# A change to a kernel

A Trainium2 kernel in raw Bass. Each change is traced through the code before it is run; then its result is given, and at the end why.

## The inputs

From the reference program:

~~~python
kernel_name = 'mk_early_fusion_d1_tok_img256_08f12c'
~~~

The reference program's inputs, by name, type and shape:

~~~text
x: float32 [8, 1, 224, 224]
txt: float32 [8, 77, 256]
L0_tok_W: float32 [256, 49]
L0_tok_b: float32 [256]
L0_tok_pos: float32 [1, 1024, 256]
L0_attn_Wq: float32 [256, 256]
L0_attn_bq: float32 [256]
L0_attn_Wk: float32 [256, 256]
L0_attn_bk: float32 [256]
L0_attn_Wv: float32 [256, 256]
L0_attn_bv: float32 [256]
L0_attn_Wo: float32 [256, 256]
L0_attn_bo: float32 [256]
L0_ffn_Wr: float32 [256, 8]
L0_ffn_br: float32 [8]
L0_ffn_W1: float32 [8, 256, 512]
L0_ffn_b1: float32 [8, 512]
L0_ffn_W2: float32 [8, 512, 256]
L0_ffn_b2: float32 [8, 256]
L0_ffn_gamma: float32 [256]
L0_ffn_beta: float32 [256]
~~~

## The kernel

This version passes the check below. Parts that the changes do not touch are left out, as marked.

~~~python
from contextlib import ExitStack
import concourse.bass as bass
from concourse import mybir
F32 = mybir.dt.float32
F32R = mybir.dt.float32r
U32 = mybir.dt.uint32
I32 = mybir.dt.int32
ALU = mybir.AluOpType
ACT = mybir.ActivationFunctionType
AX_X = mybir.AxisListType.X
AX_XY = mybir.AxisListType.XY
P = 128
NB = 8
IMG, PATCH = 224, 7
SIDE = IMG // PATCH
NIMG = SIDE * SIDE
PD = PATCH * PATCH
NTXT = 77
S = NIMG + NTXT
D = 256
DH = D // P
NE, F = 8, 512
FQ = F // P
TOPK = 2
NT = (S + P - 1) // P
TC = 3
NC = NT // TC
# ... lines 28 to 37 left out
NIT = NIMG // P
NF = TOPK * FQ
NPG = 2 * SIDE // 4
GPI = SIDE // 4
def build(nc, x, txt, Wt, bt, pos, Wq, bq, Wk, bk, Wv, bv, Wo, bo, Wr, br, W1, b1, W2, b2, gamma, beta, out):
    with ExitStack() as ctx:
# ... lines 44 to 57 left out
        route_w = sb("route_w", [P, NB * TOPK])
        route_i = sb("route_i", [1, NB * TOPK], I32)
# ... lines 60 to 93 left out
        posb = sb("posb", [P, NIT, D], F32, ph)
        wtT = sb("wtT", [PD, D], F32, ph)
        pst = sb("pst", [PD, CW], F32, ph)
        st1 = sb("st1", [P, TC, 6], F32, ph)
        mv1 = sb("mv1", [P, TC, 2], F32, ph)
# ... lines 99 to 115 left out
        diag_w = sb("diag_w", [NB, NB, TOPK], F32, ff)
# ... lines 117 to 121 left out
        h_hi = sb("h_hi", [P, TOPK * FQ, CW], F32R, ff)
        h_lo = sb("h_lo", [P, TOPK * FQ, CW], F32R, ff)
        w1_hi = sb("w1_hi", [P, TOPK, DH, F], F32R, ff)
        w1_lo = sb("w1_lo", [P, TOPK, DH, F], F32R, ff)
        w2_hi = sb("w2_hi", [P, TOPK, FQ, D], F32R, ff)
        w2_lo = sb("w2_lo", [P, TOPK, FQ, D], F32R, ff)
        w1_raw = sb("w1_raw", [P, TOPK, DH, F], F32, ff)
        w2_raw = sb("w2_raw", [P, TOPK, FQ, D], F32, ff)
        b2_raw = sb("b2_raw", [P, TOPK, D], F32, ff)
        b1_sb = sb("b1_sb", [P, NB * TOPK * FQ], F32, ff)
        b1_cur = sb("b1_cur", [P, NF], F32, ff)
        w_cur = sb("w_cur", [P, TOPK], F32, ff)
# ... lines 134 to 137 left out
        yb = sb("yb", [P, TC, D], F32, ff)
# ... lines 139 to 142 left out
        rs3 = sb("rs3", [P, TC], F32, ff)
        ff.close()
        ps = ctx.enter_context(nc.psum_tensor("ps", [P, 8, 512], F32))
        scores = ps[:, 0:3, 0:SW]
        T0, T1, T2, AUX, OB = 3, 4, 5, 6, 7
        TB = (T0, T1, T2)
# ... lines 149 to 168 left out
        h_ready = sem("h_ready")
        h_done = sem("h_done")
        st1_done = sem("st1_done")
        mv1_done = sem("mv1_done")
# ... lines 173 to 178 left out
        xt_lo = sem("xt_lo")
        xt_copied = sem("xt_copied")
# ... lines 181 to 200 left out
        o_done = sem("o_done")
# ... lines 202 to 214 left out
        b1_in = sem("b1_in")
# ... lines 216 to 220 left out
        cur_done = sem("cur_done")
# ... lines 222 to 227 left out
        x2b_ready = sem("x2b_ready")
# ... lines 229 to 235 left out
        y_ready = sem("y_ready")
        y_done = sem("y_done")
# ... lines 238 to 243 left out
        out_ready = sem("out_ready")
# ... lines 245 to 254 left out
        def nrows(c, j):
            return LASTR if c == NC - 1 and j == TC - 1 else P
        def nxt(b, c):
            return (b + 1, 0) if c == NC - 1 else (b, c + 1)
        def wait_apart(eng, counter, value):
            eng.wait_ge(counter, value)
            eng.sem_inc(waits_apart, 1)
        def z_at(t, r):
            return Z[0:r, bass.ds(t, 1), :].rearrange("p o d -> p (o d)")
        def v_at(V, b, t, r):
            return V[0:r, bass.ds((b % 2) * NT + t, 1), :].rearrange("p o d -> p (o d)")
        def patches(b, lo=0, n=NIMG):
            first = b * NT + NIT // 2
            return Z[0:PD, bass.ds(first, NIT // 2), :].rearrange("p t d -> p (t d)")[:, lo:lo + n]
        def xT_at(X, b, h, lo, n):
            return X[:, bass.ds(b % 2, 1), h, lo:lo + n].rearrange("p o n -> p (o n)")
        def xt_psum(bank, r):
            return ps[:, bank, 0:DH * P].rearrange("p (h t) -> p h t", h=DH)[:, :, 0:r]
# ... lines 273 to 283 left out
        def _(sp):
            for g in range(2):
                sp.dma_start(img[:, g, :], x[4 * g:4 * g + 4, 0].rearrange("b (i r) w -> (b i) (r w)", r=PATCH)
                             ).then_inc(ld_img, 16)
            for w_dram, w_sb in ((Wq, wq_sb), (Wk, wk_sb), (Wv, wv_sb), (Wo, wo_sb)):
                sp.dma_start(w_sb[:], w_dram.rearrange("(h p) d -> p h d", p=P)).then_inc(ld_w, 16)
            sp.dma_start(wt_sb[:], Wt.rearrange("(h p) k -> p h k", p=P)).then_inc(ld_w, 16)
            with nc.allow_non_contiguous_dma("three bias vectors laid on partitions, once"):
                for n, b_dram in enumerate((bq, bk, bv)):
                    sp.dma_start(bcol[:, n, :], b_dram.rearrange("(h p) -> p h", p=P)).then_inc(ld_w, 16)
            sp.dma_start(bt_row[:], bt.partition_broadcast(P)).then_inc(ld_w, 16)
            sp.dma_start(v_bias[:, D:D + 1], bq[0:1].partition_broadcast(P)).then_inc(ld_w, 16)
            sp.dma_start(v_bias[:, D + 1:D + 2], bk[0:1].partition_broadcast(P)).then_inc(ld_w, 16)
            sp.dma_start(posb[:], pos[0].rearrange("(t p) d -> p t d", p=P)).then_inc(ld_w, 16)
            sp.dma_start(Z[0:NTXT, :, :].rearrange("p (b t) d -> p b t d", t=NT)[:, :, NT - 1, :],
                         txt.rearrange("b p d -> p b d")).then_inc(ld_txt, 16)
            sp.dma_start(bo_row[:], bo.partition_broadcast(P)).then_inc(ld_rows, 16)
            sp.dma_start(br_row[:], br.partition_broadcast(NB)).then_inc(ld_rows, 16)
            sp.dma_start(wr_sb[:], Wr.rearrange("(h p) e -> p h e", p=P)).then_inc(ld_rows, 16)
            sp.wait_ge(r_v, 16)
            sp.dma_start(route_i[:], top_i[:, 0:TOPK].bitcast(I32)).then_inc(r_idx, 16)
            sp.wait_ge(r_idx, 16)
            def load_experts(b):
                for k in range(TOPK):
                    e = sp.value_load(route_i[0:1, bass.ds(b * TOPK + k, 1)], min_val=0, max_val=NE - 1)
                    sp.dma_start(w1_raw[:, k], W1[bass.ds(e, 1)].rearrange("o (h p) f -> p (o h) f", p=P)
                                 ).then_inc(w1_in, 16)
                    with nc.allow_non_contiguous_dma("an expert's bias laid on partitions"):
                        sp.dma_start(b1_sb[:, bass.ds((b * TOPK + k) * FQ, FQ)],
                                     b1[bass.ds(e, 1)].rearrange("o (q p) -> p (o q)", p=P)).then_inc(b1_in, 16)
                    sp.dma_start(w2_raw[:, k], W2[bass.ds(e, 1)].rearrange("o (q p) d -> p (o q) d", p=P)
                                 ).then_inc(w2_in, 16)
                    sp.dma_start(b2_raw[:, k], b2[bass.ds(e, 1)].rearrange("o d -> (o d)").partition_broadcast(P)
                                 ).then_inc(b2_in, 16)
            sp.dma_start(gamma_row[:], gamma.partition_broadcast(P)).then_inc(ld_ffn, 16)
            sp.dma_start(beta_row[:], beta.partition_broadcast(P)).then_inc(ld_ffn, 16)
            load_experts(0)
            def store(b, c, has_next):
                if c == 0 and has_next:
                    sp.wait_ge(w1_lod, b + 1)
                    sp.wait_ge(w2_lod, b + 1)
                    sp.wait_ge(b2_done, b + 1)
# ... lines 326 to 332 stand in the diff
            for j in range(TC):
                sp.wait_ge(stored[j], 16 * (1 + NB * NC))
        @block.gpsimd
        def _(pool):
            pool.memset(ones[:], 1.0).then_inc(c_zero, 1)
            pool.memset(half_neg[:], -0.5).then_inc(c_zero, 1)
            pool.memset(probs[:, S:], 0.0).then_inc(c_zero, 1)
            pool.memset(mv1[:], 0.0).then_inc(c_zero, 1)
# ... lines 341 to 348 left out
            def ln1_and_bo(b, c):
                t = b * NT + c * TC
                wait_apart(pool, mv1_done, t + TC)
                pool.tensor_scalar(ve1[:], mv1[:, :, 1], EPS, None, ALU.add).then_inc(ve1_done, 1)
                pool.wait_ge(ve1_done, b * NC + c + 1)
                pool.tensor_tensor(rs1[:], ve1[:], half_neg[:], ALU.pow).then_inc(rs1_done, 1)
                for j in range(TC):
                    r = nrows(c, j)
                    wait_apart(pool, xn_ready, t + j + 1)
                    pool.tensor_tensor(z_at(t + j, r), z_at(t + j, r), bo_row[0:r, :], ALU.add).then_inc(zb_ready, 1)
            def ln2_sum(b, c, j):
                r = nrows(c, j)
# ... lines 361 to 363 left out
                pool.tensor_scalar(ve2[0:r, j:j + 1], mv2[0:r, j, 1:2], EPS, None, ALU.add).then_inc(ve2_done, 1)
# ... lines 365 to 370 left out
                pool.tensor_copy(rstd2[0:r, bass.ds(t, 1)], rs2[0:r, j:j + 1]).then_inc(kept2, 1)
                wait_apart(pool, nmr2_done, t + 1)
                pool.tensor_copy(nmr2[0:r, bass.ds(t, 1)], nm2[0:r, j:j + 1]).then_inc(kept2, 1)
                pool.tensor_scalar(x2t[0:r, :], zs[0:r, k, :], rs2[0:r, j:j + 1], nm2[0:r, j:j + 1],
                                   ALU.mult, ALU.add).then_inc(x2_done, 1)
                wait_apart(pool, x2_done, 2 + t + 1)
                a = acc[0:r, bass.ds(b, 1), :].rearrange("p o d -> p (o d)")
                pool.tensor_tensor(a, a, x2t[0:r, :], ALU.add).then_inc(acc_done, 1)
# ... lines 379 to 382 left out
            def body(b, c, has_next):
                if has_next:
# ... lines 385 to 387 left out
                ln2_sum(b, c, 2)
            batches(pool, body)
            def add_beta(b, c):
                t = b * NT + c * TC
                for j in range(TC):
# ... lines 393 to 407 stand in the diff
                t = b * NT + c * TC
                more = has_next or c < NC - 1
                if more:
                    add_beta(*nxt(b, c))
                for j in range(TC):
                    r = nrows(c, j)
                    wait_apart(pool, mv3_done, t + j + 1)
                    pool.tensor_scalar(ve3[0:r, j:j + 1], mv3[0:r, j, 1:2], EPS, None, ALU.add).then_inc(ve3_done, 1)
# ... lines 416 to 428 stand in the diff
            act.wait_ge(ld_img, 32)
            act.activation(*image_views(1), ACT.Copy).then_inc(im_act, 1)
            for g in range(1, NPG, 2):
                act.wait_ge(pt_ready, g + 1)
                for dst, src in patch_views(g):
                    ins = act.activation(dst, src, ACT.Copy)
                ins.then_inc(pt_odd, 1)
            def stage_patches(b, c):
                n = width(c) - NTXT if c == NC - 1 else CW
                act.activation(pst[:, 0:n], patches(b, c * CW, n), ACT.Copy).then_inc(pst_ready, 1)
            def split_xt(b, c, j, bank):
                r = nrows(c, j)
                act.wait_ge(xt_ready, b * NT + c * TC + j + 1)
                act.activation(xs_hi[:, :, j * P:j * P + r], xt_psum(bank, r), ACT.Copy).then_inc(xt_hi, 1)
            def split_v(b, c, j):
                r = nrows(c, j)
                wait_apart(act, v_f, b * NT + c * TC + j + 1)
                act.activation(v_at(V_hi, b, c * TC + j, r), vf[0:r, j % 2, 0:D], ACT.Copy).then_inc(v_hi, 1)
            def split_g(b, c):
                w = width(c)
                for h, bank in ((0, T2), (1, AUX)):
                    act.wait_ge(g_ready, DH * (b * NC + c) + h + 1)
                    act.activation(G_hi[:, h, 0:w], ps[:, bank, 0:w], ACT.Identity, bias=g_bias[:, h:h + 1]
                                   ).then_inc(g_hi, 1)
            def exp_tile(b, c, j):
                r = nrows(c, j)
# ... lines 455 to 460 left out
            for c in range(NC):
                if c:
                    act.wait_ge(h_ready, c * TC)
                stage_patches(0, c)
                if c:
                    act.wait_ge(xt_copied, 2 * c)
                for j, bank in ((0, AUX), (1, T0), (2, T1)):
                    split_xt(0, c, j, bank)
                for j in range(TC):
                    split_v(0, c, j)
            split_g(0, 0)
            act.wait_ge(c_zero, 9)
            exp_tile(0, 0, 0)
            def body(b, c, has_next):
                t = b * NT + c * TC
                more = has_next or c < NC - 1
                if has_next:
                    wait_apart(act, h_ready, (b + 1) * NIT + c * TC)
                    stage_patches(b + 1, c)
                for j in range(TC):
                    for u in range(NC):
# ... lines 482 to 500 stand in the diff
                        split_v(b + 1, c, 1)
                        split_v(b + 1, c, 2)
            batches(act, body)
            for n, (need, dst, src, w) in enumerate(((4, 1, 0, NE), (12, 4, 3, NE), (17, 7, 6, TOPK))):
                act.wait_ge(r_v, need)
                act.activation(small[:, dst, 0:w], small[:, src, 0:w], ACT.Exp, bias=small[:, 9 + n, 0:1],
                               accum_out=small[:, 9 + n, 1:2]).then_inc(r_a, 1)
            def split_w1(b):
                act.wait_ge(w1_in, 16 * TOPK * (b + 1))
                act.activation(w1_hi[:].rearrange("p a b c -> p (a b c)"), w1_raw[:].rearrange("p a b c -> p (a b c)"),
                               ACT.Copy).then_inc(w1_hid, 1)
            def split_w2(b):
                act.wait_ge(w2_in, 16 * TOPK * (b + 1))
                for k in range(TOPK):
                    act.activation(w2_hi[:, k].rearrange("p a b -> p (a b)"), w2_raw[:, k].rearrange("p a b -> p (a b)"),
                                   ACT.Copy, scale=w_cur[:, k:k + 1]).then_inc(w2_hid, 1)
            def split_xf(b, c, h):
                w = width(c)
                act.wait_ge(xf_ready, DH * (b * NC + c) + h + 1)
                act.activation(xf_hi[:, h, 0:w], ps[:, XB, 0:w], ACT.Copy).then_inc(xf_hid, 1)
            act.wait_ge(r_v, 22)
            split_xf(0, 0, 0)
            split_xf(0, 0, 1)
            split_w1(0)
            def ffn(b, c, has_next):
# ... lines 526 to 534 stand in the diff
                    act.wait_ge(h_lod, n + f + 1)
                    act.activation(gel[:, f % 4, 0:w], ps[:, f % 4, 0:w], ACT.Gelu,
# ... lines 537 to 546 stand in the diff
        def _(dve):
            dve.wait_ge(ld_img, 32)
            dve.tensor_copy(*image_views(0)).then_inc(im_dve, 1)
            for g in range(0, NPG, 2):
                dve.wait_ge(pt_ready, g + 1)
# ... lines 552 to 581 left out
            dve.wait_ge(su_pe, 6)
            link(dve.tensor_copy(v_bias[:, 0:D], ps[:, 4, 0:D]))
            link(dve.tensor_copy(v_bias[:, D + 2:D + 3], ps[:, 4, D:D + 1]))
            link(dve.memset(v_bias[:, D + 3:VW], 0.0))
            dve.tensor_tensor(posb[:], posb[:], bt_row[:].unsqueeze(1).to_broadcast([P, NIT, D]), ALU.add
# ... lines 587 to 603 stand in the diff
                for j in range(TC):
                    r = nrows(c, j)
                    dve.tensor_scalar(xn[0:r, j, :], z_at(t + j, r), mv1[0:r, j, 0:1], rs1[0:r, j:j + 1],
                                      ALU.subtract, ALU.mult).then_inc(xn_ready, 1)
            def low_xt(b, c, j, bank):
                r = nrows(c, j)
                s = slice(j * P, j * P + r)
                dve.wait_ge(xt_hi, b * NT + c * TC + j + 1)
                dve.tensor_tensor(xs_lo[:, :, s], xt_psum(bank, r), xs_hi[:, :, s].bitcast(F32), ALU.subtract
                                  ).then_inc(xt_lo, 1)
            def copy_xT(b, c):
                n = width(c)
                dve.wait_ge(xt_lo, b * NT + c * TC + TC)
                for src, dst in ((xs_hi, xT_hi), (xs_lo, xT_lo)):
                    dve.tensor_copy(dst[:, bass.ds(b % 2, 1), :, c * CW:c * CW + n].rearrange("p o h n -> p (o h) n"),
                                    src[:, :, 0:n]).then_inc(xt_copied, 1)
            def value_sum(b, c, j, bank):
                r = nrows(c, j)
                t = b * NT + c * TC + j
                used = 3 * (t if j == 0 else t - 1)
                if type(used) is not int or used > 0:
                    dve.wait_ge(v_info, used)
                dve.wait_ge(v_ready, t + 1)
                dve.tensor_tensor(vf[0:r, j % 2, :], ps[0:r, bank, 0:VW], v_bias[0:r, :], ALU.add).then_inc(v_f, 1)
            def low_v(b, c, j):
                t = b * NT + c * TC + j
                r = nrows(c, j)
                dve.wait_ge(v_hi, t + 1)
                dve.tensor_tensor(v_at(V_lo, b, c * TC + j, r), vf[0:r, j % 2, 0:D], v_at(V_hi, b, c * TC + j, r).bitcast(F32),
                                  ALU.subtract).then_inc(v_lo, 1)
                qz = q_zero[0:r, j % 2:j % 2 + 1]
                dve.tensor_scalar(qz, vf[0:r, j % 2, D:D + 1], 0.0, None, ALU.not_equal).then_inc(v_info, 1)
                dve.tensor_copy(c_row[0:r, bass.ds(t, 1)], vf[0:r, j % 2, D + 2:D + 3]).then_inc(v_info, 1)
                dve.wait_ge(v_info, 3 * t + 2)
                dve.tensor_scalar(mask[0:r, bass.ds(t, 1)], vf[0:r, j % 2, D + 1:D + 2], 0.0, qz, ALU.not_equal, ALU.mult
                                  ).then_inc(v_info, 1)
            def low_g(b, c):
                w = width(c)
                for h, bank in ((0, T2), (1, AUX)):
                    dve.wait_ge(g_hi, DH * (b * NC + c) + h + 1)
                    dve.scalar_tensor_tensor(out=G_lo[:, h, 0:w], in0=ps[:, bank, 0:w], scalar=g_bias[:, h:h + 1],
                                             in1=G_hi[:, h, 0:w].bitcast(F32), op0=ALU.add, op1=ALU.subtract
                                             ).then_inc(g_lo, 1)
            def shift(b, c, j):
                t = b * NT + c * TC + j
                r = nrows(c, j)
                cr = c_row[0:r, bass.ds(t, 1)]
                dve.wait_ge(v_info, 3 * (t + 1))
                dve.wait_ge(s_ready, t + 1)
                dve.reduce_max(smax[0:r, j, 0:1], scores[0:r], AX_XY).then_inc(max_done, 1)
                dve.wait_ge(max_done, t + 1)
                dve.tensor_tensor(smax[0:r, j, 1:2], smax[0:r, j, 0:1], cr, ALU.add).then_inc(full_max, 1)
# ... lines 656 to 669 stand in the diff
                dve.wait_ge(x2_done, 2 + t - (T > 0))
                dve.wait_ge(o_ready, t + 1)
                dve.scalar_tensor_tensor(out=zs[0:r, T % 2, :], in0=ps[0:r, OB, 0:D], scalar=smax[0:r, j, 5:6],
                                         in1=z_at(t, r), op0=ALU.mult, op1=ALU.add).then_inc(o_done, 1)
                dve.wait_ge(o_done, t + 1)
                dve.bn_stats(st2[0:r, j, :], zs[0:r, T % 2, :]).then_inc(st2_done, 1)
                dve.tensor_copy(z_at(t, r), zs[0:r, T % 2, :]).then_inc(z_back, 1)
# ... lines 677 to 684 stand in the diff
                copy_xT(0, c)
                value_sum(0, c, 0, T2)
                value_sum(0, c, 1, AUX)
                low_v(0, c, 0)
                value_sum(0, c, 2, T0)
                low_v(0, c, 1)
                low_v(0, c, 2)
            low_g(0, 0)
            shift(0, 0, 0)
            def body(b, c, has_next):
# ... lines 695 to 732 stand in the diff
                rstep[0] += 1
                ins.then_inc(r_v, 1)
                dve.wait_ge(r_v, rstep[0])
            sm = lambda i: small[:, i, :]
            dve.wait_ge(r_pe, 1)
# ... lines 738 to 740 left out
            rlink(dve.tensor_tensor(sm(0), ps[0:NB, 1, 0:NE], br_row[:], ALU.add))
# ... lines 742 to 761 left out
            rlink(dve.tensor_scalar(small[:, 14, 0:TOPK], small[:, 7, 0:TOPK], small[:, 11, 3:4], None, ALU.mult))
            for k in range(TOPK):
                rlink(dve.tensor_scalar(diag_w[:, :, k], ident[0:NB, 0:NB], small[:, 14, k:k + 1], None, ALU.mult))
            dve.wait_ge(r_pe, 4)
            rlink(dve.tensor_copy(route_w[:], ps[:, 3, 0:NB * TOPK]))
            def low_w1(b):
                dve.wait_ge(w1_hid, b + 1)
# ... lines 769 to 774 stand in the diff
                    v = "p a b -> p (a b)"
                    ins = dve.scalar_tensor_tensor(
                        out=w2_lo[:, k].rearrange(v), in0=w2_raw[:, k].rearrange(v),
                        scalar=route_w[:, bass.ds(b * TOPK + k, 1)], in1=w2_hi[:, k].rearrange(v).bitcast(F32),
                        op0=ALU.mult, op1=ALU.subtract)
                ins.then_inc(w2_lod, 1)
            def sum_b2(b):
                dve.wait_ge(b2_in, 16 * TOPK * (b + 1))
                dve.tensor_scalar(b2_sum[:], b2_raw[:, 0, :], route_w[:, bass.ds(b * TOPK, 1)], None, ALU.mult
                                  ).then_inc(b2_half, 1)
                dve.wait_ge(b2_half, b + 1)
                dve.scalar_tensor_tensor(out=b2_sum[:], in0=b2_raw[:, 1, :], scalar=route_w[:, bass.ds(b * TOPK + 1, 1)],
                                         in1=b2_sum[:], op0=ALU.mult, op1=ALU.add).then_inc(b2_done, 1)
            def low_xf(b, c, h):
                w = width(c)
                dve.wait_ge(xf_hid, DH * (b * NC + c) + h + 1)
                dve.tensor_tensor(xf_lo[:, h, 0:w], ps[:, XB, 0:w], xf_hi[:, h, 0:w].bitcast(F32), ALU.subtract
                                  ).then_inc(xf_lod, 1)
            def ln3(b, c, j):
# ... lines 794 to 799 stand in the diff
                dve.bn_stats(st3[0:r, j, :], yb[0:r, j, :]).then_inc(st3_done, 1)
                wait_apart(dve, st3_done, t + 1)
                dve.bn_aggr(mv3[0:r, j, :], st3[0:r, j, :]).then_inc(mv3_done, 1)
            def norm3(b, c, j):
                t = b * NT + c * TC + j
                r = nrows(c, j)
                dve.wait_ge(rs3_done, t + 1)
                dve.tensor_scalar(yb[0:r, j, :], yb[0:r, j, :], mv3[0:r, j, 0:1], rs3[0:r, j:j + 1],
                                  ALU.subtract, ALU.mult).then_inc(nrm_done, 1)
                dve.wait_ge(nrm_done, t + 1)
                dve.tensor_tensor(yb[0:r, j, :], yb[0:r, j, :], gamma_row[0:r, :], ALU.mult).then_inc(gam_done, 1)
# ... lines 811 to 817 stand in the diff
            for j in range(TC):
                dve.tensor_scalar(x2s[:, j, :], z_at(j, P), rstd2[:, j:j + 1], nmr2[:, j:j + 1], ALU.mult, ALU.add
                                  ).then_inc(x2s_ready, 1)
            dve.wait_ge(ld_ffn, 32)
# ... lines 822 to 827 stand in the diff
            def ffn(b, c, has_next):
                n = NF * (b * NC + c)
                w = width(c)
                more = has_next or c < NC - 1
                for f in range(NF + 1):
                    if f < NF:
                        dve.wait_ge(gelu_done, n + f + 1)
                        dve.tensor_copy(h_hi[:, f, 0:w], gel[:, f % 4, 0:w]).then_inc(h_hid, 1)
                    if f:
                        g = f - 1
                        dve.wait_ge(h_hid, n + g + 1)
                        dve.tensor_tensor(h_lo[:, g, 0:w], gel[:, g % 4, 0:w], h_hi[:, g, 0:w].bitcast(F32),
# ... lines 840 to 853 stand in the diff
                ln3(b, c, 1)
                norm3(b, c, 0)
                ln3(b, c, 2)
                norm3(b, c, 1)
                norm3(b, c, 2)
            batches(dve, ffn)
        @block.tensor
        def _(pe):
# ... lines 862 to 880 left out
            for hd in range(DH):
                for he in range(DH):
                    m = pe.matmul(ps[:, 6, hd * D:(hd + 1) * D], wq_sb[:, he, hd * P:(hd + 1) * P], wk_sb[:, he, :],
# ... lines 884 to 886 left out
            for hd in range(DH):
                for he in range(DH):
                    m = pe.matmul(ps[:, 7, hd * D:(hd + 1) * D], wv_sb[:, he, hd * P:(hd + 1) * P], woT[:, he, :],
# ... lines 890 to 892 left out
            for hd in range(DH):
                d = slice(hd * P, (hd + 1) * P)
                pe.matmul(ps[:, 5, hd * 4:hd * 4 + 1], wq_sb[:, 0, d], ident[:, 0:1], start=True, stop=True)
                pe.matmul(ps[:, 5, hd * 4 + 1:hd * 4 + 2], wk_sb[:, 0, d], ident[:, 0:1], start=True, stop=True)
                for he in range(DH):
                    pe.matmul(ps[:, 5, hd * 4 + 2:hd * 4 + 3], wq_sb[:, he, d], bcol[:, 1, he:he + 1],
                              start=(he == 0), stop=(he == DH - 1))
                for he in range(DH):
                    m = pe.matmul(ps[:, 5, 16 + hd:17 + hd], wk_sb[:, he, d], bcol[:, 0, he:he + 1],
# ... lines 902 to 918 left out
            def embed(c, j, bank):
                m = pe.matmul(ps[:, bank, 0:D], pst[:, j * P:(j + 1) * P], wtT[:], start=True, stop=True)
                m.then_inc(h_ready, 1)
            def turn_xn(b, c, j, bank):
                r = nrows(c, j)
                pe.wait_ge(xn_ready, b * NT + c * TC + j + 1)
                for h in range(DH):
                    m = pe.transpose(ps[:, bank, h * P:h * P + r], xn[0:r, j, h * P:(h + 1) * P], ident[0:r, 0:r])
                m.then_inc(xt_ready, 1)
            def values(b, c, j, bank):
                r = nrows(c, j)
                pe.wait_ge(xt_lo, b * NT + c * TC + j + 1)
# ... lines 931 to 940 stand in the diff
                r = nrows(c, j)
                pe.wait_ge(g_lo, DH * (b * NC + c + 1))
                if c == 0 and j == 0:
                    pe.wait_ge(xt_copied, 2 * NC * (b + 1))
                s = slice(j * P, j * P + r)
# ... lines 946 to 949 left out
            def turn_probs(b, c, j, before):
                t = b * NT + c * TC + j
                r = nrows(c, j)
# ... lines 953 to 957 left out
                        kt = u * TC + k
                        m = pe.transpose(ps[:, TB[u], k * P:k * P + r], probs[0:r, kt * P:(kt + 1) * P], ident[0:r, 0:r])
                    m.then_inc(t_ready, 1)
            def attend(b, c, j):
                t = b * NT + c * TC + j
# ... lines 963 to 968 stand in the diff
                    for kt in range(u * TC, (u + 1) * TC):
                        kr = LASTR if kt == NT - 1 else P
                        for PT, V in ((PT_hi, V_hi), (PT_hi, V_lo), (PT_lo, V_hi)):
                            m = pe.matmul(ps[0:r, OB, 0:D], PT[0:kr, kt, 0:r], v_at(V, b, kt, kr),
                                          start=(n == 0), stop=(n == 3 * NT - 1))
                            n += 1
                m.then_inc(o_ready, 1)
            for c in range(NC):
# ... lines 977 to 979 left out
                for j, bank in ((0, AUX), (1, T0), (2, T1)):
                    if c * TC + j < NIT:
                        embed(c, j, bank)
                for j, bank in ((0, AUX), (1, T0), (2, T1)):
                    turn_xn(0, c, j, bank)
                for j, bank in ((0, T2), (1, AUX), (2, T0)):
                    if j:
                        pe.wait_ge(xt_lo, c * TC + j)
                    values(0, c, j, bank)
            pe.wait_ge(v_f, NT)
            queries(0, 0)
            scores_of(0, 0, 0)
            def body(b, c, has_next):
                t = b * NT + c * TC
                more = has_next or c < NC - 1
                pn = (b + 1) * NT + c * TC if has_next else NB * NT
                hn = (b + 1) * NIT + c * TC
                m = b * NC + c
                bn, cn = nxt(b, c)
                turn_probs(b, c, 0, [[(v_f, pn - 1)], [(v_f, pn)], []])
                scores_of(b, c, 1)
                if has_next:
                    pe.wait_ge(pst_ready, (b + 1) * NC + c + 1)
                    embed(c, 0, AUX)
                    pe.wait_ge(t_lo, NC * t + 1)
                    embed(c, 1, T0)
                    if c < NC - 1:
# ... lines 1007 to 1026 stand in the diff
                    values(b + 1, c, 0, AUX)
                turn_probs(b, c, 2, [[(xt_lo, pn + 2)], [(xt_lo, pn + 3)], [(g_lo, DH * (m + 1) + 1)]]
                           if has_next else [[], [], [(g_lo, DH * (m + 1) + 1)] if more else []])
                if more:
                    scores_of(bn, cn, 0)
                if has_next:
                    pe.wait_ge(t_lo, NC * (t + 2) + 1)
                    values(b + 1, c, 1, T0)
                    pe.wait_ge(t_lo, NC * (t + 2) + 2)
                    values(b + 1, c, 2, T1)
# ... lines 1037 to 1051 left out
            pe.matmul(ps[:, 3, 0:NB * TOPK], ones[0:NB, :], diag_w[:].rearrange("p b k -> p (b k)"),
                      start=True, stop=True).then_inc(r_pe, 1)
            def turn_x2(b, c, h):
                m = b * NC + c
                pe.wait_ge(x2s_ready, TC * (m + 1))
                for j in range(TC):
                    r = nrows(c, j)
# ... lines 1059 to 1063 left out
            def ffn(b, c, has_next):
                m = b * NC + c
                n = NF * m
                t = b * NT + c * TC
                w = width(c) + width(c) % 2
                more = has_next or c < NC - 1
# ... lines 1070 to 1072 left out
                for f in range(NF):
# ... lines 1074 to 1079 left out
                if more:
                    turn_x2(*nxt(b, c), 0)
                if c == 0:
                    pe.wait_ge(w2_lod, b + 1)
                for j in range(TC):
                    r = nrows(c, j)
                    pe.wait_ge(y_done, t + j + 1)
                    i = 0
                    for f in range(NF):
# ... lines 1089 to 1091 left out
                        for H, W in ((h_hi, w2_hi), (h_hi, w2_lo), (h_lo, w2_hi)):
                            ins = pe.matmul(ps[0:r, Y0 + j, 0:D], H[:, f, j * P:j * P + r], W[:, k, q, :],
                                            start=(i == 0), stop=(i == 3 * NF - 1))
                            i += 1
                    ins.then_inc(y_ready, 1)
                    if j == 0 and more:
                        pe.wait_ge(xf_lod, DH * (m + 1) + 1)
                        turn_x2(*nxt(b, c), 1)
# ... lines 1100 to 1117 left out
~~~

## The check

Each version is built for the chip and then run in the instruction-level simulator with its race detector on. The run must end, and the outputs must be finite and agree with the reference within bounds. A version can fail by a data race, a semaphore race, a deadlock, NaN or inf, wrong values, a read of memory that it has not written, or a refusal by the build. The simulator fills memory that was never written with NaN and refuses most reads of bytes that still belong to an earlier tile. The race detector takes semaphore waits and drains, with what follows from them, as order. Queue order serves between TensorE's matmuls and transposes, except in the row-tile case below; on another engine it does not order a compute instruction's write after an earlier compute instruction's read, whatever the distance. It also counts as data races, when nothing orders them, two engines on one PSUM bank and 32-partition quadrant, reads included; two matmuls from different row tiles of one tiling mode into one bank and quadrant; and two Pool instructions in which different Q7 cores both read or both write the same 16 partitions, the cores being counted from each operand's start partition. A wait on an engine's compute instruction covers its earlier compute instructions. Most reads of SBUF or PSUM bytes last written under another tensor's name are refused, padding included.

## Change 1, to the kernel above

~~~diff
--- before.py
+++ after.py
@@ -326,7 +326,7 @@
                     load_experts(b + 1)
                 for j in range(TC):
                     r = nrows(c, j)
-                    sp.wait_ge(out_ready, b * NT + c * TC + j + 1)
+                    sp.wait_ge(out_ready, TC + b * NT + c * TC + j + 1)
                     sp.dma_start(out[bass.ds(b, 1), c * CW + j * P:c * CW + j * P + r, :].rearrange("o p d -> (o p) d"),
                                  ob[0:r, j, :]).then_inc(stored[j], 16)
             batches(sp, store)
@@ -393,15 +393,16 @@
                     r = nrows(c, j)
                     wait_apart(pool, x2s_ready, t + j + 1)
                     pool.tensor_tensor(z_at(t + j, r), z_at(t + j, r), beta_row[0:r, :], ALU.add).then_inc(zbeta, 1)
-            def make_x2b(b, c):
+            def make_x2b(b, c, tiles=range(TC)):
                 wait_apart(pool, b2_done, b + 1)
-                for j in range(TC):
+                for j in tiles:
                     r = nrows(c, j)
                     pool.tensor_tensor(x2b[0:r, j, :], x2s[0:r, j, :], b2_sum[0:r, :], ALU.add
                                        ).then_inc(x2b_ready, 1)
             pool.wait_ge(ld_ffn, 32)
             for j in range(TC):
                 pool.memset(ve3[:, j:j + 1], 1.0).then_inc(stored[j], 16)
+            pool.memset(rs3[:], 0.0).then_inc(out_ready, TC)
             add_beta(0, 0)
             make_x2b(0, 0)
             def ffn(b, c, has_next):
@@ -416,13 +417,13 @@
                     pool.wait_ge(ve3_done, t + j + 1)
                     pool.tensor_tensor(rs3[0:r, j:j + 1], ve3[0:r, j:j + 1], half_neg[0:r, 0:1], ALU.pow
                                        ).then_inc(rs3_done, 1)
+                    if more:
+                        make_x2b(*nxt(b, c), [j])
                 for j in range(TC):
                     r = nrows(c, j)
                     pool.wait_ge(gam_done, t + j + 1)
                     wait_apart(pool, stored[j], 16 * (b * NC + c + 1))
                     pool.tensor_tensor(ob[0:r, j, :], yb[0:r, j, :], z_at(t + j, r), ALU.add).then_inc(out_ready, 1)
-                if more:
-                    make_x2b(*nxt(b, c))
             batches(pool, ffn)
         @block.scalar
         def _(act):
@@ -482,19 +483,19 @@
                         act.wait_ge(t_ready, NC * (t + j) + u + 1)
                         act.activation(PT_hi[:, TC * u:TC * (u + 1), :].rearrange("p a b -> p (a b)"),
                                        ps[:, TB[u], 0:CW], ACT.Copy).then_inc(t_hi, 1)
+                    if j == 1:
+                        if has_next:
+                            act.wait_ge(xt_copied, 2 * ((b + 1) * NC + c))
+                            split_xt(b + 1, c, 0, AUX)
+                            split_xt(b + 1, c, 1, T0)
+                            split_xt(b + 1, c, 2, T1)
+                        if more:
+                            split_g(*nxt(b, c))
                     if j < TC - 1:
                         exp_tile(b, c, j + 1)
                     elif more:
                         exp_tile(*nxt(b, c), 0)
-                    if j == 0 and has_next:
-                        act.wait_ge(xt_copied, 2 * ((b + 1) * NC + c))
-                        split_xt(b + 1, c, 0, AUX)
                     if j == 1:
-                        if has_next:
-                            split_xt(b + 1, c, 1, T0)
-                            split_xt(b + 1, c, 2, T1)
-                        if more:
-                            split_g(*nxt(b, c))
                         if has_next:
                             split_v(b + 1, c, 0)
                     if j == 2 and has_next:
@@ -526,9 +527,6 @@
                 n = NF * (b * NC + c)
                 w = width(c)
                 if c == 0:
-                    wait_apart(act, b1_in, 16 * TOPK * (b + 1))
-                    act.activation(b1_cur[:], b1_sb[:, bass.ds(b * NF, NF)], ACT.Copy).then_inc(cur_done, 1)
-                    act.activation(w_cur[:], route_w[:, bass.ds(b * TOPK, TOPK)], ACT.Copy).then_inc(cur_done, 1)
                     act.wait_ge(cur_done, 2 * (b + 1))
                 for f in range(NF):
                     act.wait_ge(f_ready, n + f + 1)
@@ -537,10 +535,11 @@
                                    bias=b1_cur[:, f:f + 1]).then_inc(gelu_done, 1)
                     if c == 0 and f == 1:
                         split_w2(b)
+                if has_next or c < NC - 1:
+                    split_xf(*nxt(b, c), 0)
                 if c == NC - 1 and has_next:
                     split_w1(b + 1)
                 if has_next or c < NC - 1:
-                    split_xf(*nxt(b, c), 0)
                     split_xf(*nxt(b, c), 1)
             batches(act, ffn)
         @block.vector
@@ -587,17 +586,23 @@
                               ).then_inc(su_done, 1)
             dve.wait_ge(su_done, 1)
             dve.wait_ge(ld_txt, 16)
-            def tokens(b, c, j, bank):
-                t = b * NT + c * TC + j
-                r = nrows(c, j)
-                T = c * TC + j
-                if T < NIT:
-                    dve.wait_ge(h_ready, b * NIT + T + 1)
-                    dve.tensor_tensor(z_at(t, P), ps[:, bank, 0:D], posb[:, T, :], ALU.add).then_inc(h_done, 1)
-                    wait_apart(dve, h_done, b * NIT + T + 1)
-                dve.bn_stats(st1[0:r, j, :], z_at(t, r)).then_inc(st1_done, 1)
-                wait_apart(dve, st1_done, t + 1)
-                dve.bn_aggr(mv1[0:r, j, :], st1[0:r, j, :]).then_inc(mv1_done, 1)
+            def tokens(b, c):
+                t = b * NT + c * TC
+                for j, bank in ((0, AUX), (1, T0), (2, T1)):
+                    T = c * TC + j
+                    if T < NIT:
+                        dve.wait_ge(h_ready, b * NIT + T + 1)
+                        dve.tensor_tensor(z_at(t + j, P), ps[:, bank, 0:D], posb[:, T, :], ALU.add).then_inc(h_done, 1)
+                for j in range(TC):
+                    T = c * TC + j
+                    r = nrows(c, j)
+                    if T < NIT:
+                        wait_apart(dve, h_done, b * NIT + T + 1)
+                    dve.bn_stats(st1[0:r, j, :], z_at(t + j, r)).then_inc(st1_done, 1)
+                for j in range(TC):
+                    r = nrows(c, j)
+                    wait_apart(dve, st1_done, t + j + 1)
+                    dve.bn_aggr(mv1[0:r, j, :], st1[0:r, j, :]).then_inc(mv1_done, 1)
             def normal1(b, c):
                 t = b * NT + c * TC
                 dve.wait_ge(rs1_done, b * NC + c + 1)
@@ -656,14 +661,20 @@
                 dve.wait_ge(full_max, t + 1)
                 dve.tensor_scalar(smax[0:r, j, 2:3], cr, smax[0:r, j, 1:2], SCALE, ALU.subtract, ALU.mult
                                   ).then_inc(shift_done, 1)
-            def finish(b, c, j):
+            def invert_sum(b, c, j):
                 t = b * NT + c * TC + j
                 r = nrows(c, j)
                 dve.wait_ge(exp_done, t + 1)
                 dve.reciprocal(smax[0:r, j, 4:5], smax[0:r, j, 3:4]).then_inc(rinv_done, 1)
+            def mask_sum(b, c, j):
+                t = b * NT + c * TC + j
+                r = nrows(c, j)
                 dve.wait_ge(rinv_done, t + 1)
                 dve.tensor_tensor(smax[0:r, j, 5:6], mask[0:r, bass.ds(t, 1)], smax[0:r, j, 4:5], ALU.mult
                                   ).then_inc(rs_done, 1)
+            def finish(b, c, j):
+                t = b * NT + c * TC + j
+                r = nrows(c, j)
                 dve.wait_ge(rs_done, t + 1)
                 dve.wait_ge(zb_ready, t + 1)
                 T = c * TC + j
@@ -677,8 +688,7 @@
                 wait_apart(dve, st2_done, t + 1)
                 dve.bn_aggr(mv2[0:r, j, :], st2[0:r, j, :]).then_inc(mv2_done, 1)
             for c in range(NC):
-                for j, bank in ((0, AUX), (1, T0), (2, T1)):
-                    tokens(0, c, j, bank)
+                tokens(0, c)
                 normal1(0, c)
                 for j, bank in ((0, AUX), (1, T0), (2, T1)):
                     low_xt(0, c, j, bank)
@@ -695,38 +705,44 @@
                 t = b * NT + c * TC
                 more = has_next or c < NC - 1
                 for j in range(TC):
+                    invert_sum(b, c, j)
                     for u in range(NC):
                         dve.wait_ge(t_hi, NC * (t + j) + u + 1)
                         s = slice(TC * u, TC * (u + 1))
                         dve.tensor_tensor(PT_lo[:, s, :].rearrange("p a b -> p (a b)"), ps[:, TB[u], 0:CW],
                                           PT_hi[:, s, :].rearrange("p a b -> p (a b)").bitcast(F32), ALU.subtract
                                           ).then_inc(t_lo, 1)
-                    if j < TC - 1:
-                        shift(b, c, j + 1)
-                    elif more:
-                        shift(*nxt(b, c), 0)
-                    if j == 0 and has_next:
-                        for i, bank in ((0, AUX), (1, T0), (2, T1)):
-                            tokens(b + 1, c, i, bank)
-                        normal1(b + 1, c)
+                    mask_sum(b, c, j)
+                    if j == 0:
+                        shift(b, c, 1)
+                        if has_next:
+                            tokens(b + 1, c)
                     if j == 1:
+                        if has_next:
+                            normal1(b + 1, c)
+                        finish(b, c, 0)
+                        if has_next:
+                            low_xt(b + 1, c, 0, AUX)
+                        shift(b, c, 2)
+                        if more:
+                            low_g(*nxt(b, c))
                         if has_next:
                             low_xt(b + 1, c, 1, T0)
                             low_xt(b + 1, c, 2, T1)
                             copy_xT(b + 1, c)
+                        finish(b, c, 1)
+                        if has_next:
+                            value_sum(b + 1, c, 0, AUX)
+                            low_v(b + 1, c, 0)
+                    if j == 2:
                         if more:
-                            low_g(*nxt(b, c))
-                    if j == 2 and has_next:
-                        value_sum(b + 1, c, 1, T0)
-                        value_sum(b + 1, c, 2, T1)
-                        low_v(b + 1, c, 1)
-                        low_v(b + 1, c, 2)
-                    finish(b, c, j)
-                    if j == 0 and has_next:
-                        low_xt(b + 1, c, 0, AUX)
-                    if j == 1 and has_next:
-                        value_sum(b + 1, c, 0, AUX)
-                        low_v(b + 1, c, 0)
+                            shift(*nxt(b, c), 0)
+                        if has_next:
+                            value_sum(b + 1, c, 1, T0)
+                            value_sum(b + 1, c, 2, T1)
+                            low_v(b + 1, c, 1)
+                            low_v(b + 1, c, 2)
+                        finish(b, c, 2)
             batches(dve, body)
             rstep = [0]
             def rlink(ins):
@@ -769,6 +785,10 @@
                 v = "p a b c -> p (a b c)"
                 dve.tensor_tensor(w1_lo[:].rearrange(v), w1_raw[:].rearrange(v), w1_hi[:].rearrange(v).bitcast(F32),
                                   ALU.subtract).then_inc(w1_lod, 1)
+            def take_cur(b):
+                dve.wait_ge(b1_in, 16 * TOPK * (b + 1))
+                dve.tensor_copy(b1_cur[:], b1_sb[:, bass.ds(b * NF, NF)]).then_inc(cur_done, 1)
+                dve.tensor_copy(w_cur[:], route_w[:, bass.ds(b * TOPK, TOPK)]).then_inc(cur_done, 1)
             def low_w2(b):
                 for k in range(TOPK):
                     dve.wait_ge(w2_hid, TOPK * b + k + 1)
@@ -794,6 +814,7 @@
                 t = b * NT + c * TC + j
                 r = nrows(c, j)
                 dve.wait_ge(x2b_ready, t + 1)
+                dve.wait_ge(out_ready, t + 1)
                 dve.wait_ge(y_ready, t + 1)
                 dve.tensor_tensor(yb[0:r, j, :], ps[0:r, Y0 + j, 0:D], x2b[0:r, j, :], ALU.add).then_inc(y_done, 1)
                 dve.wait_ge(y_done, TC + t + 1)
@@ -811,7 +832,7 @@
             def make_x2s(b, c, j):
                 t = b * NT + c * TC + j
                 r = nrows(c, j)
-                dve.wait_ge(x2b_ready, b * NT + c * TC)
+                dve.wait_ge(x2b_ready, b * NT + (c - 1) * TC + j + 1)
                 dve.tensor_scalar(x2s[0:r, j, :], z_at(t, r), rstd2[0:r, bass.ds(t, 1)], nmr2[0:r, bass.ds(t, 1)],
                                   ALU.mult, ALU.add).then_inc(x2s_ready, 1)
             dve.wait_ge(kept2, 2 * NB * NT)
@@ -822,6 +843,7 @@
             sum_b2(0)
             low_xf(0, 0, 0)
             low_xf(0, 0, 1)
+            take_cur(0)
             low_w1(0)
             dve.memset(st3[:, 0, :], 0.0).then_inc(h_lod, 4)
             dve.memset(st3[:, 1, :], 0.0).then_inc(y_done, TC)
@@ -840,14 +862,15 @@
                                           ALU.subtract).then_inc(h_lod, 1)
                     if c == 0 and f == 2:
                         low_w2(b)
-                    if more and 3 <= f < 3 + TC:
-                        make_x2s(*nxt(b, c), f - 3)
+                    if more and 1 <= f < 1 + TC:
+                        make_x2s(*nxt(b, c), f - 1)
+                if more:
+                    low_xf(*nxt(b, c), 0)
                 if c == NC - 1 and has_next:
+                    take_cur(b + 1)
                     low_w1(b + 1)
                     dve.wait_ge(x2b_ready, NT * (b + 1))
                     sum_b2(b + 1)
-                if more:
-                    low_xf(*nxt(b, c), 0)
                 ln3(b, c, 0)
                 if more:
                     low_xf(*nxt(b, c), 1)
@@ -931,10 +954,13 @@
                 s = slice(j * P, j * P + r)
                 three(ps[0:r, bank, 0:VW], [[X[:, h, s] for h in range(DH)] for X in (xs_hi, xs_lo)],
                       [[W[:, h, :] for h in range(DH)] for W in (WV_hi, WV_lo)]).then_inc(v_ready, 1)
-            def queries(b, c):
+            def queries(b, c, second=()):
                 w = width(c) + width(c) % 2
                 pe.wait_ge(xt_copied, 2 * (b * NC + c + 1))
                 for hd, bank in ((0, T2), (1, AUX)):
+                    if hd:
+                        for s, v in second:
+                            pe.wait_ge(s, v)
                     three(ps[:, bank, 0:w], [[A[:, h, hd * P:(hd + 1) * P] for h in range(DH)] for A in (A_hi, A_lo)],
                           [[xT_at(X, b, h, c * CW, w) for h in range(DH)] for X in (xT_hi, xT_lo)]).then_inc(g_ready, 1)
             def scores_of(b, c, j):
@@ -963,6 +989,8 @@
                 r = nrows(c, j)
                 if c == 0 and j == 0:
                     pe.wait_ge(v_lo, NT * (b + 1))
+                if type(t) is not int or t:
+                    pe.wait_ge(o_done, t)
                 n = 0
                 for u in range(NC):
                     pe.wait_ge(t_lo, NC * t + u + 1)
@@ -1007,20 +1035,19 @@
                         pe.wait_ge(t_lo, NC * t + 2)
                         embed(c, 2, T1)
                 attend(b, c, 0)
-                if has_next:
-                    turn_xn(b + 1, c, 0, AUX)
                 nh = min(TC, NIT - c * TC)
                 turn_probs(b, c, 1, [[(h_done, hn + 2)], [(h_done, hn + nh)], []] if has_next else [[], [], []])
                 scores_of(b, c, 2)
                 if has_next:
+                    pe.wait_ge(h_done, hn + 1)
+                    turn_xn(b + 1, c, 0, AUX)
                     pe.wait_ge(t_lo, NC * (t + 1) + 1)
                     turn_xn(b + 1, c, 1, T0)
                     pe.wait_ge(t_lo, NC * (t + 1) + 2)
                     turn_xn(b + 1, c, 2, T1)
-                    pe.wait_ge(xt_lo, pn + 1)
                 if more:
                     pe.wait_ge(t_lo, NC * (t + 1) + 3)
-                    queries(bn, cn)
+                    queries(bn, cn, [(xt_lo, pn + 1)] if has_next else [])
                 attend(b, c, 1)
                 if has_next:
                     pe.wait_ge(g_lo, DH * (m + 2))
~~~

### Trace

1. Hunks in order.
- SP `store`: `out_ready` threshold raised by TC.
- Pool `make_x2b`: takes a tile list. A memset of `rs3` adds 3 to `out_ready`. x2b of the next chunk is made inside the rstd loop instead of after the `ob` adds.
- ACT body: all three `split_xt` and `split_g` move ahead of `exp_tile(b, c, 2)` (banks AUX, T0, T1, T2).
- ACT ffn: the `b1_cur`/`w_cur` copies are removed; `split_xf(.,0)` goes before `split_w1`.
- DVE `tokens`: three loops over st1, mv1, z.
- DVE `finish`: split into `invert_sum`, `mask_sum`, `finish`; the body is reordered.
- DVE `take_cur` added; `ln3` gains an `out_ready` wait; `make_x2s` gets a per-tile wait and runs at f = 1..3; `low_xf(.,0)` is earlier.
- PE: `queries` waits for xt_lo before its AUX half; `attend` waits on `o_done`; `turn_xn(.,0,AUX)` moves after `scores_of(b, c, 2)`.

2. `out_ready`. Only Pool increments it: 3 at the memset, then 1 per tile. The store of tile t waits t+4, which is met exactly when tile t's `ob` add is done. `ln3` of tile t waits t+1: for t=0,1,2 the memset meets it; for t=3 it needs 4, tile 0's add; for t=71 it needs 72, tile 68's add. That is the last reader of `yb[:, j]`. The same wait covers `gam_done` of tile t-3, and with it the DVE reads of `mv3[j]` and `st3[j]`. The order once given by the late x2b is replaced.

3. Does the early memset of `rs3` hit bytes of the first phase still in use? It follows `pool.wait_ge(ld_ffn, 32)`. SP issues those DMAs after `r_idx`, hence after `r_v` 16, which DVE reaches after its whole attention body and after waits on ACT and PE router work. The neighbouring `ve3` memset stands at the same place. The later pow writes of rs3 use the same partition start, so the same cores.

4. x2b early. Pool writes `x2b[j]` of the next chunk after `wait_apart(pool, mv3_done, t + j + 1)`; DVE's `ln3` read of x2b[j] precedes that bn_aggr and was waited by y_done. Its source x2s is ready because `add_beta(*nxt)` waited on all three x2s_ready. At c=NC-1 it needs `b2_done` b+2: DVE runs `sum_b2(b + 1)` before `ln3(b, c, 0)`, and that needs x2b_ready NT*(b+1), produced in Pool's ffn(b, 1). No cycle. b2_sum is overwritten only after every x2b of batch b.

5. `make_x2s`. For nxt=(0,1), j=0 the wait is 0+0+0+1=1, chunk (0,0)'s x2b tile 0, the reader of x2s[0]. For nxt=(1,0), j=2 it is 9-3+3=9, tile 8. Right. Does PE still read x2s when it is overwritten at f=1? `turn_x2(cur, 1)` ran in the preceding PE ffn, and DVE waited on xf_hid for it in `low_xf(cur, 1)`. Closed.

6. `take_cur`. take_cur(0) waits b1_in 32, both expert DMAs. take_cur(b+1) runs after DVE waited gelu_done n+NF, so all gelu reads of b1_cur are over; w_cur's reads by `split_w2(b)` were waited through w2_hid in `low_w2`. ACT reads behind cur_done 2*(b+1), both copies. The loads of b+1 are issued in SP's `store(b, 0)`, whose needs (w1_lod, w2_lod, b2_done at b+1) precede chunk 2. route_w was written on DVE and waited by rlink. For `split_w1(b + 1)` after `split_xf`, xf_ready comes from `turn_x2(nxt, 0)` right after the FFN1 matmuls, independent of w1. DVE calls low_xf then low_w1, matching ACT's order.

7. tokens. The three z adds wait h_ready each. Is st1[j] rewritten after its bn_aggr read with order? Between chunks, normal1's rs1_done wait follows Pool's mv1_done wait. mv1[j] was last read by normal1; `low_xt` waits xt_hi, behind xt_ready and xn_ready, before the next tokens call. Patches in tiles 4..7: c=1 writes tiles 3..5 while stage 2 reads tile 7 only; tile 5's columns 384..511 were staged before embed, which h_ready follows. Closed.

8. Attention deadlock walk, has_next.
- DVE j=0: invert, three t_lo, mask, shift 1, tokens. PE: turn_probs 0, scores 1, embeds, attend 0, turn_probs 1 (needs h_done hn+2 and hn+nh; at c=2, nh=2), scores 2.
- DVE j=1: t_lo, then normal1. This needs Pool's ln1_and_bo. Lines 385 to 387 are left out, but the old DVE order also ran normal1 before finish 0, and the new one keeps that.
- finish 0 needs o_ready t+1, from attend 0, already issued. PE then does turn_xn 0, 1, 2 after xn_ready and t_lo; ACT split_xt 0 feeds low_xt 0. shift 2 needs scores 2, issued before turn_xn. PE queries: the T2 half, then xt_lo pn+1 from low_xt 0, then the AUX half; ACT split_xt 1, 2, split_g; DVE low_g, low_xt 1, 2, copy_xT. When nxt is (b+1,0), xt_copied 2*((b+1)*NC+1) came at c=0.
- attend 1 needs o_done t+1, from finish 0, done. finish 1 waits attend 1; its x2_done value is tile t-1's, in the older Pool work. value_sum 0 follows values 0, which waits g_lo DH*(m+2).
- ACT exp 2 needs shift 2 only. split_v 0 follows. j=2: turn_probs 2, scores(nxt,0), shift(nxt,0), values 1, 2, low_v, finish 2. attend 2 waits o_done t+2, met by finish 1. The PE lines 1037 to 1051 are left out; any attend 2 there meets that wait.
Without has_next, queries carries no xt_lo wait, and AUX was freed by v_f in turn_probs 0 and g_lo in scores_of. No cycle.

9. PT_lo was formerly protected by finish 0's o_ready before j=1's writes. Is it now overwritten while attend 0 reads? ACT and DVE writes of j=1 follow t_ready NC*(t+1)+u+1, from transposes that PE issues after attend 0. The Trainium skill's TensorE page says matmuls start and complete in program order, so that wait covers attend 0. Closed; the same holds for j=2.

10. OB: attend t now writes only after o_done t, the read of tile t-1. At t=0 the wait is for 0, which is met at once. Only the scalar_tensor_tensor increments o_done, and finish's own t+1 wait uses the same count.

11. smax and banks. ACT's write of smax[j,3] in the next chunk follows shift_done, behind invert_sum of this chunk. smax[j,5] is rewritten by mask_sum after finish waited o_done; smax[j,4] after rs_done. AUX: embed, tokens read (h_done hn+1), turn_xn 0, split/low_xt (xt_lo pn+1), queries, low_g, values: each step waited. T0 and T1: t_lo before turn_xn, xt_lo before turn_probs 2. G_hi is overwritten after g_ready, behind scores 2. xs_hi waits xt_copied, and the earlier v_f covers PE's reads; xs_lo follows through xt_hi. vf slots: value_sum(2) waits 3*(t-1), covering low_v 0.

12. No fault found. The riskiest accesses are the early PT_lo writes, closed by `dve.wait_ge(t_hi, NC * (t + j) + u + 1)` behind PE order, and the yb rewrite, closed by `dve.wait_ge(out_ready, t + 1)`. The remaining risk is in omitted lines such as the Pool body order. The forecast is a pass.

Verdict before the run: it passes the check (chance of passing: 88 in 100).

### Result

The version passed the check.

## Why change 1 passed

A near version failed with a data race:

~~~text
RaceCondition: Single-core race (core 0)
WRITE(yb) without proper synchronization with prior op READ(yb) which is Pool instruction #662, but this WRITE is only synchronized with Pool instructions through #661.
Prior Instruction I-964 :  PL TensorTensor out=[dt.float32@ob_set:[[768, 128], [1, 256]]] in=[dt.float32@yb_set:[[768, 128], [1, 256]], dt.float32@Z_set:R[Pool_tmp_969][[18432, 128], [1, 256]]] op=AluOpType.add  update:S[out_ready]++1
[cut]
~~~

From that version to this one:

~~~diff
--- before.py
+++ after.py
@@ -327,5 +327,5 @@
                 for j in range(TC):
                     r = nrows(c, j)
-                    sp.wait_ge(out_ready, b * NT + c * TC + j + 1)
+                    sp.wait_ge(out_ready, TC + b * NT + c * TC + j + 1)
                     sp.dma_start(out[bass.ds(b, 1), c * CW + j * P:c * CW + j * P + r, :].rearrange("o p d -> (o p) d"),
                                  ob[0:r, j, :]).then_inc(stored[j], 16)
@@ -403,4 +403,5 @@
             for j in range(TC):
                 pool.memset(ve3[:, j:j + 1], 1.0).then_inc(stored[j], 16)
+            pool.memset(rs3[:], 0.0).then_inc(out_ready, TC)
             add_beta(0, 0)
             make_x2b(0, 0)
@@ -814,4 +815,5 @@
                 r = nrows(c, j)
                 dve.wait_ge(x2b_ready, t + 1)
+                dve.wait_ge(out_ready, t + 1)
                 dve.wait_ge(y_ready, t + 1)
                 dve.tensor_tensor(yb[0:r, j, :], ps[0:r, Y0 + j, 0:D], x2b[0:r, j, :], ALU.add).then_inc(y_done, 1)
~~~

What decides it is the checker's rule on order: DVE may rewrite `yb[0:r, j, :]` only after a wait that covers Pool's earlier read of it. Before the change, `make_x2b(*nxt(b, c))` stood after the `ob` adds on Pool, so `dve.wait_ge(x2b_ready, t + 1)` also covered those adds, which read `yb`. The change moves x2b ahead of the adds, and that cover is gone.

`dve.wait_ge(out_ready, t + 1)` in `ln3` replaces it. The memset of `rs3` adds 3 first, so for tile t the wait means that adds 0 to t-3 are complete, and tile t-3 used the same `yb[:, j]`. Tiles 0 to 2 pass on the memset alone. SP's threshold rises by TC, so each store still waits for its own add.

The near version lacks exactly these three edits. Its message names a yb write against `PL TensorTensor ... in=yb_set ... update:S[out_ready]++1`, Pool #662, with order only through #661. The instruction is the `ob` add. #661 is likely the last early x2b add, which DVE reached through `make_x2s`. The tile is likely j=0, since the operands show no offset.

On a chip. No chip run of this version is shown, and a pass in the simulator leaves that open.

The trace in hindsight. The forecast was right. Step 2 decided it: the threshold t+1 with the offset of 3 covers the last Pool reader of `yb[:, j]`. Its values recount: tile 3 needs 4, tile 0's add; tile 71 needs 72, tile 68's add. No step that the verdict rests on is false. Step 1 misdescribes one move: `split_xt(b + 1, c, 0, AUX)` already stood ahead of `exp_tile(b, c, 2)`, and the change moves it later, from j = 0 to j = 1; only the other two `split_xt` calls and `split_g` move ahead of that `exp_tile`. Step 8 rested partly on left-out Pool lines (385 to 387) and PE lines (1037 to 1051), and step 11 on the unprinted body of `exp_tile`. The pass settles those doubts for the simulator only. The near run confirms that the `out_ready` wait is needed; removal of the other new waits, such as `pe.wait_ge(o_done, t)`, was not run.

To carry over. When a producer's signalled write is moved ahead of other work on its queue, list the reads that the old signal covered by position, and check that the consumer has a wait with the right count for each buffer it rewrites.
